# Moving constant row fills from the Pool engine to the Vector engine in a hand-synchronised linear-attention plus MoE kernel

A Trainium2 kernel in raw Bass, reviewed for correctness before it was run.

## The reference

~~~python
import numpy as np
import jax
import jax.numpy as jnp
def _softmax(x, axis=-1):
    return jax.nn.softmax(x, axis=axis)
def _gelu(x):
    return jax.nn.gelu(x, approximate=True)
def _silu(x):
    return jax.nn.silu(x)
def _sigmoid(x):
    return jax.nn.sigmoid(x)
def _layernorm(x, axis=-1, eps=1e-05):
    m = jnp.mean(x, axis=axis, keepdims=True)
    v = jnp.var(x, axis=axis, keepdims=True)
    return (x - m) / jnp.sqrt(v + eps)
def _scatter_add(tgt, idx, src, axis=0):
    return tgt.at[idx].add(src)
def _segment_sum(src, seg, n):
    return jax.ops.segment_sum(src, seg, n)
kernel_name = 'mk_seq_preln_d1_jaxref_r8_72a439'
def setup_inputs(seed: int=0):
    np.random.seed(seed)
    _w = jnp.asarray
    def _L0_attn_setup():
        import jax, jax.numpy as jnp
        import numpy as np
        B, N, D = (4, 512, 128)
        H, F = (16, 128)
        HD = D // H
        key = jax.random.key(seed)
        k1, k2, k3, k4, k5 = jax.random.split(key, 5)
        x = jax.random.normal(k1, (B, N, D), dtype=jnp.float32)
        W_qkv = jax.random.normal(k2, (3 * D, D), dtype=jnp.float32) * np.sqrt(2.0 / D)
        proj = jax.random.normal(k3, (H, HD, F), dtype=jnp.float32) / np.sqrt(HD)
        W_out = jax.random.normal(k4, (D, D), dtype=jnp.float32) * np.sqrt(2.0 / D)
        b_out = jnp.zeros((D,), dtype=jnp.float32)
        return {'x': x, 'W_qkv': W_qkv, 'proj': proj, 'W_out': W_out, 'b_out': b_out}
    _L0_attn_in = _L0_attn_setup()
    def _L0_ffn_setup():
        import jax, jax.numpy as jnp
        import numpy as np
        EMBED_DIM = 128
        HIDDEN_DIM = 512
        NUM_EXPERTS = 8
        TOP_K = 2
        key = jax.random.key(seed)
        ks = jax.random.split(key, 4)
        std1 = float(np.sqrt(2.0 / EMBED_DIM))
        std2 = float(np.sqrt(2.0 / HIDDEN_DIM))
        x = jax.random.normal(ks[0], (1, 256, EMBED_DIM), dtype=jnp.float32)
        w_router = jax.random.normal(ks[1], (EMBED_DIM, NUM_EXPERTS), dtype=jnp.float32) * 0.02
        w1 = jax.random.normal(ks[2], (NUM_EXPERTS, EMBED_DIM, HIDDEN_DIM), dtype=jnp.float32) * std1
        b1 = jnp.zeros((NUM_EXPERTS, HIDDEN_DIM), dtype=jnp.float32)
        w2 = jax.random.normal(ks[3], (NUM_EXPERTS, HIDDEN_DIM, EMBED_DIM), dtype=jnp.float32) * std2
        b2 = jnp.zeros((NUM_EXPERTS, EMBED_DIM), dtype=jnp.float32)
        return {'x': x, 'w_router': w_router, 'w1': w1, 'b1': b1, 'w2': w2, 'b2': b2}
    _L0_ffn_in = _L0_ffn_setup()
    _d = {'L0_attn_x': _L0_attn_in['x'], 'L0_attn_W_qkv': _L0_attn_in['W_qkv'], 'L0_attn_proj': _L0_attn_in['proj'], 'L0_attn_W_out': _L0_attn_in['W_out'], 'L0_attn_b_out': _L0_attn_in['b_out'], 'L0_ffn_w_router': _L0_ffn_in['w_router'], 'L0_ffn_w1': _L0_ffn_in['w1'], 'L0_ffn_b1': _L0_ffn_in['b1'], 'L0_ffn_w2': _L0_ffn_in['w2'], 'L0_ffn_b2': _L0_ffn_in['b2']}
    _x0 = _d['L0_attn_x']
    _d['L0_attn_x'] = jax.random.normal(jax.random.fold_in(jax.random.key(seed), 1), (8, 256, 128), dtype=_x0.dtype)
    del _x0
    return _d
def reference(L0_attn_x, L0_attn_W_qkv, L0_attn_proj, L0_attn_W_out, L0_attn_b_out, L0_ffn_w_router, L0_ffn_w1, L0_ffn_b1, L0_ffn_w2, L0_ffn_b2):
    def _L0_attn_ref(x, W_qkv, proj, W_out, b_out):
        import jax, jax.numpy as jnp
        import numpy as np
        B, N, D = (4, 512, 128)
        H, F = (16, 128)
        HD = D // H
        b, n, d = x.shape
        qkv = x @ W_qkv.T
        q, k, v = jnp.split(qkv, 3, axis=-1)
        reshp = lambda t: t.reshape(b, n, H, HD).transpose(0, 2, 1, 3)
        q, k, v = (reshp(q), reshp(k), reshp(v))
        q_p = jax.nn.elu(jnp.einsum('bhnd,hdf->bhnf', q, proj)) + 1.0
        k_p = jax.nn.elu(jnp.einsum('bhnd,hdf->bhnf', k, proj)) + 1.0
        kv = jnp.einsum('bhnf,bhnd->bhfd', k_p, v)
        attn = jnp.einsum('bhnf,bhfd->bhnd', q_p, kv)
        k_sum = k_p.sum(axis=2)
        z = 1.0 / (jnp.einsum('bhnf,bhf->bhn', q_p, k_sum) + 1e-08)
        attn = attn * z[..., None]
        attn = attn.transpose(0, 2, 1, 3).reshape(b, n, d)
        return attn @ W_out.T + b_out
    def _L0_ffn_ref(x, w_router, w1, b1, w2, b2):
        import jax, jax.numpy as jnp
        import numpy as np
        EMBED_DIM = 128
        HIDDEN_DIM = 512
        NUM_EXPERTS = 8
        TOP_K = 2
        orig_shape = x.shape
        xf = x.reshape(-1, EMBED_DIM)
        logits = xf @ w_router
        probs = jax.nn.softmax(logits, axis=-1)
        topk_w, topk_idx = jax.lax.top_k(probs, TOP_K)
        mask = jax.nn.one_hot(topk_idx, NUM_EXPERTS, dtype=xf.dtype)
        weights = jnp.sum(topk_w[..., None] * mask, axis=1)
        h = jnp.einsum('te,ieh->tih', xf, w1) + b1
        h = jax.nn.gelu(h)
        out = jnp.einsum('tih,ihe->tie', h, w2) + b2
        out = jnp.sum(out * weights[..., None], axis=1)
        return out.reshape(orig_shape)
    x = L0_attn_x
    x = x + _L0_attn_ref(_layernorm(x, axis=-1), L0_attn_W_qkv, L0_attn_proj, L0_attn_W_out, L0_attn_b_out)
    x = x + _L0_ffn_ref(_layernorm(x, axis=-1), L0_ffn_w_router, L0_ffn_w1, L0_ffn_b1, L0_ffn_w2, L0_ffn_b2)
    return x
_drawn_inputs = setup_inputs
def setup_inputs(seed=0):
    import zlib
    import numpy as np
    out = dict(_drawn_inputs(seed))
    spreads = {'L0_attn_b_out': (0.0, 0.1), 'L0_ffn_b1': (0.0, 0.377), 'L0_ffn_b2': (0.0, 0.378)}
    factors = {}
    for name, (base, spread) in spreads.items():
        noise = np.random.default_rng([zlib.crc32(name.encode()), seed]).standard_normal(out[name].shape)
        drawn = base * np.exp(spread * noise) if base else spread * noise
        out[name] = jnp.asarray(drawn.astype(out[name].dtype))
    for name, factor in factors.items():
        out[name] = (out[name] * factor).astype(out[name].dtype)
    return out
~~~

## The kernel before

This version failed with a data race:

~~~text
RaceCondition: Serialization hazard (Pool instruction with Q7 core 6 writing SBUF partitions 96-111 then Pool instruction with Q7 core 0 writing SBUF partitions 96-111): the earlier instruction is Pool instruction #6 and engine Pool is only synchronized with Pool instructions through #4 when the current instruction issues; two Q7 cores both reading, or both writing, the same 16 SBUF partitions at the same time can corrupt data and hang the Pool engine (seen on trn2 hardware). Make the Pool engine wait for the earlier instruction's completion before it issues the current one.
Earlier instruction:
I-226 :  PL Memset out=[dt.float32@half_neg_set:[[2, 128], [1, 2]]] mode=Const constant=3204448256  update:S[set_up]++1
Current instruction:
I-227 :  PL Memset out=[dt.float32@stack_set+393216:[[4096, 1], [1, 4096]]] mode=Const constant=1065353216  update:S[set_up]++1
~~~

~~~python
from contextlib import ExitStack
import concourse.bass as bass
from concourse import mybir
F32 = mybir.dt.float32
F32R = mybir.dt.float32r
U32 = mybir.dt.uint32
ALU = mybir.AluOpType
ACT = mybir.ActivationFunctionType
AX = mybir.AxisListType
P = 128
D = 128
B, N = 8, 256
T = B * N // P
TPB = N // P
H, HD, F = 16, 8, 128
G = 4
HG = H // G
KS = 97
U = 16
RING = 4
FR = 8
VW = HD + 1
E, HID = 8, 512
C = HID // P
GT = 512
NG = T * P // GT
EPS = 1e-5
def build(nc, x, wqkvT, proj3, woT, bout, wr, w1, b1, w2, b2, ident, expert_no, pick, out):
    with ExitStack() as ctx:
        def sb(name, shape, dt=F32):
            return ctx.enter_context(nc.sbuf_tensor(name, shape, dt))
        def ps(name, shape):
            return ctx.enter_context(nc.psum_tensor(name, shape, F32))
        def sem(name):
            return ctx.enter_context(nc.semaphore(name))
        ident_s = sb("ident_s", [P, P])
        wqkvT_s = sb("wqkvT_s", [D, 3 * D])
        woT_s = sb("woT_s", [D, D])
        bout_s = sb("bout_s", [1, D])
        ones_row = sb("ones_row", [1, P])
        proj_raw = sb("proj_raw", [96, H * F])
        proj_st = sb("proj_st", [KS, H * F], F32R)
        wr_s = sb("wr_s", [D, E])
        w1_s = sb("w1_s", [D, E, HID])
        w2_s = sb("w2_s", [P, E, C, D])
        b1_s = sb("b1_s", [P, E, C])
        b2_s = sb("b2_s", [E, D])
        expert_no_s = sb("expert_no_s", [P, E])
        pick_s = sb("pick_s", [E, E, P])
        half_neg = sb("half_neg", [P, 2])
        x_all = sb("x_all", [P, T, D])
        xn = sb("xn", [P, 2, TPB, D])
        stats = sb("stats", [P, 2, TPB, 6])
        mv = sb("mv", [P, 2, TPB, 2])
        rstd = sb("rstd", [P, 2, TPB])
        xnT = sb("xnT", [D, 2, N])
        qk_hi = sb("qk_hi", [D, 2, T * P], F32R)
        qk_lo = sb("qk_lo", [D, 2, T * P], F32R)
        v_ext = sb("v_ext", [P, T, H, VW])
        stack = sb("stack", [KS, 2, G, 2, N], F32R)
        exps = sb("exps", [P, RING, 512])
        feats = sb("feats", [P, FR, 512])
        kv = sb("kv", [F, 2, H * VW])
        rden = sb("rden", [P, TPB * H])
        attn = sb("attn", [P, TPB, D])
        attnT = sb("attnT", [D, N])
        x1 = sb("x1", [P, T, D])
        xn2 = sb("xn2", [P, TPB, D])
        xn2T = sb("xn2T", [D, T * P])
        lmax = sb("lmax", [P, T])
        lexp = sb("lexp", [P, T, E])
        lsum = sb("lsum", [P, T])
        probs = sb("probs", [P, T, E])
        top8 = sb("top8", [P, T, 8])
        topi = sb("topi", [P, T, 8], U32)
        topf = sb("topf", [P, T, 2])
        chosen = sb("chosen", [P, 2, T, E])
        gate = sb("gate", [P, T, E])
        gateT = sb("gateT", [E, T * P])
        gel = sb("gel", [P, 4, GT])
        gs = sb("gs", [P, 4, GT])
        yT = sb("yT", [D, GT])
        res = sb("res", [P, GT // P, D])
        feat_ps = ps("feat_ps", [P, RING, 512])
        ta_ps = ps("ta_ps", [P, 2, 256])
        qk_ps = ps("qk_ps", [P, 512])
        kvy_ps = ps("kvy_ps", [P, 512])
        at_ps = ps("at_ps", [P, 512])
        kv_p = kvy_ps[:, 0:H * VW]
        y_p = kvy_ps[:, 144:400]
        consts_in = sem("consts_in")
        projw_in = sem("projw_in")
        ffw_in = sem("ffw_in")
        x_in = sem("x_in")
        set_up = sem("set_up")
        proj_split = sem("proj_split")
        ln_stats = sem("ln_stats")
        ln_mv = sem("ln_mv")
        ln_veps = sem("ln_veps")
        ln_rstd = sem("ln_rstd")
        ln_xn = sem("ln_xn")
        xnT_ps = sem("xnT_ps")
        xnT_sb = sem("xnT_sb")
        qk_mm = sem("qk_mm")
        v_mm = sem("v_mm")
        hi_done = sem("hi_done")
        lo_done = sem("lo_done")
        v_done = sem("v_done")
        stack_in = sem("stack_in")
        feat_mm = sem("feat_mm")
        exp_done = sem("exp_done")
        feat_done = sem("feat_done")
        feat_used = sem("feat_used")
        kv_sb = sem("kv_sb")
        den_done = sem("den_done")
        rden_done = sem("rden_done")
        attn_done = sem("attn_done")
        attnT_ps = sem("attnT_ps")
        attnT_sb = sem("attnT_sb")
        y_mm = sem("y_mm")
        x1_done = sem("x1_done")
        l2_stats = sem("l2_stats")
        l2_mv = sem("l2_mv")
        l2_veps = sem("l2_veps")
        l2_rstd = sem("l2_rstd")
        l2_xn = sem("l2_xn")
        xn2T_ps = sem("xn2T_ps")
        xn2T_sb = sem("xn2T_sb")
        logit_mm = sem("logit_mm")
        route = sem("route")
        lexp_done = sem("lexp_done")
        gateT_ps = sem("gateT_ps")
        gateT_sb = sem("gateT_sb")
        hid_mm = sem("hid_mm")
        gelu_done = sem("gelu_done")
        wb_mm = sem("wb_mm")
        gs_done = sem("gs_done")
        ex_mm = sem("ex_mm")
        yT_sb = sem("yT_sb")
        back_ps = sem("back_ps")
        res_done = sem("res_done")
        stored = sem("stored")
        dve_met, pool_met, sp_met = sem("dve_met"), sem("pool_met"), sem("sp_met")
        lg_all = qk_ps[:, 0:T * E].rearrange("p (t e) -> p t e", e=E)
        block = ctx.enter_context(nc.Block())
        @block.sync
        def _(sp):
            xt = x.rearrange("(t p) d -> p t d", p=P)
            sp.dma_start(x_all[:, 0:4, :], xt[:, 0:4, :]).then_inc(x_in, 16)
            sp.dma_start(ident_s[:], ident).then_inc(consts_in, 16)
            sp.dma_start(wqkvT_s[:], wqkvT).then_inc(consts_in, 16)
            sp.dma_start(woT_s[:], woT).then_inc(consts_in, 16)
            sp.dma_start(bout_s[:], bout).then_inc(consts_in, 16)
            sp.dma_start(proj_raw[:], proj3).then_inc(projw_in, 16)
            sp.dma_start(x_all[:, 4:T, :], xt[:, 4:T, :]).then_inc(x_in, 16)
            sp.dma_start(wr_s[:], wr).then_inc(consts_in, 16)
            sp.dma_start(expert_no_s[:], expert_no).then_inc(consts_in, 16)
            sp.dma_start(pick_s[:], pick).then_inc(consts_in, 16)
            sp.dma_start(w1_s[:], w1.rearrange("e d h -> d e h")).then_inc(ffw_in, 16)
            sp.dma_start(w2_s[:], w2.rearrange("e (c p) d -> p e c d", p=P)).then_inc(ffw_in, 16)
            sp.dma_start(b1_s[:], b1).then_inc(ffw_in, 16)
            sp.dma_start(b2_s[:], b2).then_inc(ffw_in, 16)
            hi_v = qk_hi[:].bitcast(F32).rearrange("p s (b n) -> p s b n", n=N)
            lo_v = qk_lo[:].bitcast(F32).rearrange("p s (b n) -> p s b n", n=N)
            st = stack[:].bitcast(F32)
            def stack_batch(b, k):
                for g in range(G):
                    rows = slice(32 * g, 32 * g + 32)
                    for at, src in ((0, hi_v), (32, lo_v), (64, hi_v)):
                        sp.dma_start(st[at:at + 32, k, g, :, :], src[rows, :, b, :]).then_inc(stack_in, 16)
            for b in range(2):
                sp.wait_ge(hi_done, b + 1)
                sp.wait_ge(lo_done, b + 1)
                stack_batch(b, b)
            with sp.Fori(1, B // 2) as i:
                for k in range(2):
                    sp.wait_ge(feat_mm, i * (2 * U) + (k - 1) * U)
                    sp.sem_inc(sp_met)
                    sp.wait_ge(hi_done, i * 2 + (k + 1))
                    sp.sem_inc(sp_met)
                    sp.wait_ge(lo_done, i * 2 + (k + 1))
                    sp.sem_inc(sp_met)
                    hv = qk_hi[:].bitcast(F32).rearrange("p s (i k n) -> p s i k n", n=N, k=2)
                    lv = qk_lo[:].bitcast(F32).rearrange("p s (i k n) -> p s i k n", n=N, k=2)
                    for g in range(G):
                        rows = slice(32 * g, 32 * g + 32)
                        for at, src in ((0, hv), (32, lv), (64, hv)):
                            sp.dma_start(st[at:at + 32, k, g, :, :], src[rows, :, i, k, :]).then_inc(stack_in, 16)
            ot = out.rearrange("(g t p) d -> g p t d", p=P, t=GT // P)
            for g in range(NG):
                sp.wait_ge(res_done, g + 1)
                sp.dma_start(ot[g], res[:]).then_inc(stored, 16)
                sp.wait_ge(stored, 16 * (g + 1))
        @block.gpsimd
        def _(pool):
            pool.memset(ones_row[:], 1.0).then_inc(set_up, 1)
            pool.memset(half_neg[:], -0.5).then_inc(set_up, 1)
            pool.memset(stack[96:97, :, :, :, :].bitcast(F32), 1.0).then_inc(set_up, 1)
            pool.memset(proj_st[96:97, :].bitcast(F32), 1.0).then_inc(set_up, 1)
            pool.memset(v_ext[:, :, :, HD:VW], 1.0).then_inc(set_up, 1)
            pool.wait_ge(set_up, 5)
            def rstd_of(b, k, m_sem, v_sem, r_sem):
                pool.wait_ge(m_sem, b * 2 + 2)
                pool.sem_inc(pool_met)
                pool.tensor_scalar(rstd[:, k, :], mv[:, k, :, 1], EPS, None, ALU.add).then_inc(v_sem, 1)
                pool.wait_ge(v_sem, b + 1)
                pool.tensor_tensor(rstd[:, k, :], rstd[:, k, :], half_neg[:], ALU.pow).then_inc(r_sem, 1)
            with pool.Fori(0, B // 2) as i:
                for k in range(2):
                    rstd_of(i * 2 + k, k, ln_mv, ln_veps, ln_rstd)
            with pool.Fori(0, B // 2) as i:
                for k in range(2):
                    rstd_of(i * 2 + k, k, l2_mv, l2_veps, l2_rstd)
        def batches(eng, body):
            body(0, 0, True, False)
            with eng.Fori(0, 3) as i:
                body(i * 2 + 1, 1, True, True)
                body(i * 2 + 2, 0, True, True)
            body(7, 1, True, True)
            body(8, 0, False, True)
        x_v = x_all[:].rearrange("p (i k) d -> p i (k d)", k=2)
        x1_v = x1[:].rearrange("p (i k) d -> p i (k d)", k=2)
        xn2T_v = xn2T[:].rearrange("p (b n) -> p b n", n=N)
        def at(view, b):
            return view[:, b, :]
        @block.vector
        def _(dve):
            dve.wait_ge(projw_in, 16)
            dve.tensor_copy(proj_st[0:96, :], proj_raw[:]).then_inc(proj_split, 1)
            dve.wait_ge(proj_split, 1)
            dve.tensor_tensor(proj_st[64:96, :], proj_raw[64:96, :], proj_st[64:96, :].bitcast(F32),
                              ALU.subtract).then_inc(proj_split, 1)
            xs = x_all[:].rearrange("p (i k j) d -> p i k j d", k=2, j=TPB)
            hi_s = qk_hi[:].rearrange("p s (i k n) -> p s i k n", k=2, n=N)
            lo_s = qk_lo[:].rearrange("p s (i k n) -> p s i k n", k=2, n=N)
            def lo_part(b, i, k):
                dve.wait_ge(hi_done, b + 1)
                dve.tensor_tensor(lo_s[:, :, i, k, :], qk_ps[:].rearrange("p (s n) -> p s n", s=2),
                                  hi_s[:, :, i, k, :].bitcast(F32), ALU.subtract).then_inc(lo_done, 1)
            dve.wait_ge(x_in, 32)
            with dve.Fori(0, B // 2) as i:
                for k in range(2):
                    b = i * 2 + k
                    for j in range(TPB):
                        dve.bn_stats(stats[:, k, j, :], xs[:, i, k, j, :]).then_inc(ln_stats, 1)
                    for j in range(TPB):
                        dve.wait_ge(ln_stats, b * 2 + (j + 1))
                        dve.sem_inc(dve_met)
                        dve.bn_aggr(mv[:, k, j, :], stats[:, k, j, :]).then_inc(ln_mv, 1)
                    dve.wait_ge(ln_rstd, b + 1)
                    dve.wait_ge(xnT_ps, b)
                    for j in range(TPB):
                        dve.tensor_scalar(xn[:, k, j, :], xs[:, i, k, j, :], mv[:, k, j, 0:1], rstd[:, k, j:j + 1],
                                          ALU.subtract, ALU.mult).then_inc(ln_xn, 1)
                    lo_part(b, i, k)
            def body(b, k, units, tail):
                for u in range(U if units else 0):
                    dve.wait_ge(exp_done, b * U + (u + 1))
                    if not (isinstance(b, int) and b * U + u < FR):
                        dve.wait_ge(feat_used, b * U + (u + 1 - FR))
                    dve.scalar_tensor_tensor(out=feats[:, u % FR, :], in0=exps[:, u % RING, :], scalar=1.0,
                                             in1=feat_ps[:, u % RING, :], op0=ALU.min, op1=ALU.max
                                             ).then_inc(feat_done, 1)
                    if tail:
                        piece(b, k, u)
                if not units:
                    for u in range(U):
                        piece(b, k, u)
            def piece(b, k, u):
                kp = 1 - k
                ap = at_ps[:, 0:TPB * H * VW].rearrange("p (t v) -> p t v", v=VW)
                if u == 5:
                    dve.wait_ge(feat_used, b * U)
                    dve.tensor_scalar(rden[:], ap[:, :, HD], 1e-8, None, ALU.add).then_inc(den_done, 1)
                    dve.wait_ge(den_done, b)
                    dve.reciprocal(rden[:], rden[:]).then_inc(rden_done, 1)
                    dve.wait_ge(rden_done, b)
                    dve.tensor_tensor(attn[:].rearrange("p j (h d) -> p (j h) d", d=HD), ap[:, :, 0:HD],
                                      rden[:].rearrange("p (t o) -> p t o", o=1).to_broadcast((P, TPB * H, HD)),
                                      ALU.mult).then_inc(attn_done, 1)
                if u == 9:
                    dve.wait_ge(y_mm, b)
                    dve.tensor_tensor(at(x1_v, b - 1), y_p, at(x_v, b - 1), ALU.add).then_inc(x1_done, 1)
                    dve.wait_ge(x1_done, b)
                    dve.sem_inc(dve_met)
                    xv = at(x1_v, b - 1).rearrange("p (j d) -> p j d", j=TPB)
                    for j in range(TPB):
                        dve.bn_stats(stats[:, k, j, :], xv[:, j, :]).then_inc(l2_stats, 1)
                if u == 10:
                    for j in range(TPB):
                        dve.wait_ge(l2_stats, b * 2 + (j - 1))
                        dve.sem_inc(dve_met)
                        dve.bn_aggr(mv[:, kp, j, :], stats[:, k, j, :]).then_inc(l2_mv, 1)
                if u == 12:
                    dve.wait_ge(l2_rstd, b)
                    xv = at(x1_v, b - 1).rearrange("p (j d) -> p j d", j=TPB)
                    for j in range(TPB):
                        dve.tensor_scalar(xn2[:, j, :], xv[:, j, :], mv[:, kp, j, 0:1], rstd[:, kp, j:j + 1],
                                          ALU.subtract, ALU.mult).then_inc(l2_xn, 1)
            batches(dve, body)
            dve.wait_ge(logit_mm, T)
            step = 0
            def link(ins):
                nonlocal step
                step += 1
                ins.then_inc(route, 1)
                dve.wait_ge(route, step)
            link(dve.tensor_reduce(lmax[:], lg_all, AX.X, ALU.max))
            bc = lambda t: t.rearrange("p (t o) -> p t o", o=1).to_broadcast((P, T, E))
            link(dve.tensor_tensor(lexp[:], lg_all, bc(lmax[:]), ALU.subtract))
            dve.wait_ge(lexp_done, 1)
            link(dve.tensor_reduce(lsum[:], lexp[:], AX.X, ALU.add))
            link(dve.reciprocal(lsum[:], lsum[:]))
            link(dve.tensor_tensor(probs[:], lexp[:], bc(lsum[:]), ALU.mult))
            for t in range(T):
                ins = dve.max(top8[:, t, :], probs[:, t, :])
            link(ins)
            for t in range(T):
                ins = dve.max_index(topi[:, t, :], top8[:, t, :], probs[:, t, :])
            link(ins)
            link(dve.tensor_copy(topf[:], topi[:, :, 0:2]))
            en = expert_no_s[:].rearrange("p (o e) -> p o e", o=1).to_broadcast((P, T, E))
            for r in range(2):
                link(dve.tensor_tensor(chosen[:, r, :, :], en,
                                       topf[:, :, r:r + 1].to_broadcast((P, T, E)), ALU.is_equal))
            link(dve.tensor_tensor(chosen[:, 0, :, :], chosen[:, 0, :, :], chosen[:, 1, :, :], ALU.add))
            link(dve.tensor_tensor(gate[:], probs[:], chosen[:, 0, :, :], ALU.mult))
            dve.wait_ge(ffw_in, 64)
            for g in range(NG):
                n = g * E
                for e in range(E):
                    for c in range(C):
                        m = (n + e) * C + c
                        dve.wait_ge(gelu_done, m + 1)
                        dve.wait_ge(wb_mm, n + e + 1)
                        if m >= 4:
                            dve.wait_ge(ex_mm, m - 3)
                        dve.tensor_tensor(gs[:, c, :], gel[:, c, :], at_ps[:], ALU.mult).then_inc(gs_done, 1)
                dve.wait_ge(back_ps, g + 1)
                if g:
                    dve.wait_ge(stored, 16 * g)
                dve.tensor_tensor(res[:].rearrange("p t d -> p (t d)"), kvy_ps[:],
                                  x1[:, 4 * g:4 * g + 4, :].rearrange("p t d -> p (t d)"),
                                  ALU.add).then_inc(res_done, 1)
        @block.scalar
        def _(act):
            hi_s = qk_hi[:].rearrange("p s (i k n) -> p s i k n", k=2, n=N)
            v_s = v_ext[:].rearrange("p (i k j) h v -> p i k (j h) v", k=2, j=TPB)
            with act.Fori(0, B // 2) as i:
                for k in range(2):
                    b = i * 2 + k
                    act.wait_ge(xnT_ps, b + 1)
                    act.copy(xnT[:, k, :], ta_ps[:, 0, :]).then_inc(xnT_sb, 1)
                    act.wait_ge(qk_mm, b + 1)
                    act.copy(hi_s[:, :, i, k, :], qk_ps[:].rearrange("p (s n) -> p s n", s=2)).then_inc(hi_done, 1)
                    act.wait_ge(v_mm, b + 1)
                    act.copy(v_s[:, i, k, :, 0:HD],
                             ta_ps[:, 0, :].rearrange("p (t d) -> p t d", d=HD)).then_inc(v_done, 1)
            def body(b, k, units, tail):
                for u in range(U if units else 0):
                    if u == 12:
                        act.wait_ge(feat_used, b * U + 8)
                        act.copy(kv[:, k, :], kv_p).then_inc(kv_sb, 1)
                    act.wait_ge(feat_mm, b * U + (u + 1))
                    act.activation(exps[:, u % RING, :], feat_ps[:, u % RING, :], ACT.Exp,
                                   bias=-1.0).then_inc(exp_done, 1)
                    if tail:
                        piece(b, k, u)
                if not units:
                    for u in range(U):
                        piece(b, k, u)
            def piece(b, k, u):
                if u == 9:
                    act.wait_ge(attnT_ps, b)
                    act.copy(attnT[:], ta_ps[:, 1, :]).then_inc(attnT_sb, 1)
                if u == 15:
                    act.wait_ge(xn2T_ps, b)
                    act.copy(at(xn2T_v, b - 1), ta_ps[:, 1, :]).then_inc(xn2T_sb, 1)
            batches(act, body)
            act.wait_ge(route, 2)
            act.activation(lexp[:], lexp[:], ACT.Exp).then_inc(lexp_done, 1)
            act.wait_ge(ffw_in, 64)
            for g in range(NG):
                act.wait_ge(gateT_ps, g + 1)
                act.copy(gateT[:, g * GT:(g + 1) * GT], ta_ps[0:E, :, :].rearrange("p a n -> p (a n)")
                         ).then_inc(gateT_sb, 1)
            for g in range(NG):
                for e in range(E):
                    for c in range(C):
                        m = (g * E + e) * C + c
                        act.wait_ge(hid_mm, m + 1)
                        if m >= 4:
                            act.wait_ge(gs_done, m - 3)
                        act.activation(gel[:, c, :], feat_ps[:, c, :], ACT.Gelu_apprx_tanh,
                                       bias=b1_s[:, e, c:c + 1]).then_inc(gelu_done, 1)
                act.wait_ge(ex_mm, (g + 1) * E * C)
                act.copy(yT[:], qk_ps[:]).then_inc(yT_sb, 1)
        @block.tensor
        def _(pe):
            pe.wait_ge(consts_in, 16 * 7)
            pe.wait_ge(set_up, 5)
            with pe.Fori(0, B // 2) as i:
                for k in range(2):
                    b = i * 2 + k
                    pe.wait_ge(ln_xn, b * 2 + 2)
                    pe.wait_ge(v_done, b)
                    for j in range(TPB):
                        mm = pe.transpose(ta_ps[:, 0, j * P:(j + 1) * P], xn[:, k, j, :], ident_s[:])
                    mm.then_inc(xnT_ps, 1)
                    pe.wait_ge(xnT_sb, b + 1)
                    pe.wait_ge(lo_done, b)
                    for s in range(2):
                        mm = pe.matmul(qk_ps[:, s * N:(s + 1) * N], wqkvT_s[:, s * D:(s + 1) * D], xnT[:, k, :],
                                       start=True, stop=True)
                    mm.then_inc(qk_mm, 1)
                    for j in range(TPB):
                        mm = pe.matmul(ta_ps[:, 0, j * P:(j + 1) * P], xnT[:, k, j * P:(j + 1) * P],
                                       wqkvT_s[:, 2 * D:3 * D], start=True, stop=True)
                    mm.then_inc(v_mm, 1)
            pe.wait_ge(proj_split, 2)
            v_t = v_ext[:].rearrange("p (b j) h v -> p b (j h v)", j=TPB)
            def feature(b, k, u):
                slot = u % RING
                if u < 8:
                    g, j = u // 2, u % 2
                    mm = pe.matmul(feat_ps[:, slot, :], stack[:, k, g, 1, j * P:(j + 1) * P],
                                   proj_st[:, g * 512:(g + 1) * 512], start=True, stop=True)
                else:
                    for h in (2 * (u - 8), 2 * (u - 8) + 1):
                        mm = pe.matmul(feat_ps[:, slot, (h % 2) * N:(h % 2 + 1) * N],
                                       proj_st[:, h * F:(h + 1) * F], stack[:, k, h // HG, 0, :],
                                       start=True, stop=True)
                mm.then_inc(feat_mm, 1)
            def kv_group(b, k, g):
                for h in range(HG * g, HG * g + HG):
                    for j in range(TPB):
                        f = feats[:, (2 * g + j) % FR, (h % HG) * F:(h % HG + 1) * F]
                        v0 = (j * H + h) * VW
                        mm = pe.matmul(kvy_ps[:, h * VW:(h + 1) * VW], f, v_t[:, b, v0:v0 + VW],
                                       start=(j == 0), stop=(j == TPB - 1))
                mm.then_inc(feat_used, 2)
            def attn_unit(k, m):
                for h in (2 * m, 2 * m + 1):
                    for j in range(TPB):
                        f = feats[:, (8 + m) % FR, (h % 2) * N + j * P:(h % 2) * N + (j + 1) * P]
                        o = (j * H + h) * VW
                        mm = pe.matmul(at_ps[:, o:o + VW], f, kv[:, k, h * VW:(h + 1) * VW], start=True, stop=True)
                mm.then_inc(feat_used, 1)
            def body(b, k, units, tail):
                if units:
                    pe.wait_ge(stack_in, b * (12 * 16) + 12 * 16)
                for u in range(U):
                    if units:
                        if not (isinstance(b, int) and b * U + u < RING):
                            pe.wait_ge(feat_done, b * U + (u + 1 - RING))
                        feature(b, k, u)
                        if u in (5, 7, 9, 11):
                            g = (u - 5) // 2
                            pe.wait_ge(feat_done, b * U + (2 * g + 2))
                            kv_group(b, k, g)
                        if u >= 12:
                            if u == 12:
                                pe.wait_ge(kv_sb, b + 1)
                                if not (isinstance(b, int) and b == 0):
                                    pe.wait_ge(attn_done, b)
                            pe.wait_ge(feat_done, b * U + (u - 3))
                            attn_unit(k, u - 12)
                    if tail and u < 4:
                        pe.wait_ge(feat_done, b * U + (u - 3))
                        attn_unit(1 - k, u + 4)
                    if tail and u == 8:
                        pe.wait_ge(attn_done, b)
                        if not (isinstance(b, int) and b == 1):
                            pe.wait_ge(xn2T_sb, b - 1)
                        for j in range(TPB):
                            mm = pe.transpose(ta_ps[:, 1, j * P:(j + 1) * P], attn[:, j, :], ident_s[:])
                        mm.then_inc(attnT_ps, 1)
                    if tail and u == 11:
                        pe.wait_ge(attnT_sb, b)
                        for j in range(TPB):
                            yo = kvy_ps[:, 144 + j * D:144 + (j + 1) * D]
                            pe.matmul(yo, attnT[:, j * P:(j + 1) * P], woT_s[:], start=True, stop=False)
                            mm = pe.matmul(yo, ones_row[:], bout_s[:], start=False, stop=True)
                        mm.then_inc(y_mm, 1)
                    if tail and u == 15:
                        pe.wait_ge(l2_xn, b * 2)
                        for j in range(TPB):
                            mm = pe.transpose(ta_ps[:, 1, j * P:(j + 1) * P], xn2[:, j, :], ident_s[:])
                        mm.then_inc(xn2T_ps, 1)
            batches(pe, body)
            pe.wait_ge(xn2T_sb, B)
            for t in range(T):
                mm = pe.matmul(qk_ps[:, t * E:(t + 1) * E], xn2T[:, t * P:(t + 1) * P], wr_s[:], start=True, stop=True)
                mm.then_inc(logit_mm, 1)
            pe.wait_ge(route, 12)
            for g in range(NG):
                if g:
                    pe.wait_ge(gateT_sb, g)
                for t in range(4):
                    mm = pe.transpose(ta_ps[0:E, t // 2, (t % 2) * P:(t % 2 + 1) * P], gate[:, 4 * g + t, :], ident_s[:])
                mm.then_inc(gateT_ps, 1)
            pe.wait_ge(gateT_sb, NG)
            pe.wait_ge(ffw_in, 64)
            def up(m):
                g, e, c = m // (E * C), m // C % E, m % C
                if m >= 4:
                    pe.wait_ge(gelu_done, m - 3)
                pe.matmul(feat_ps[:, c, :], w1_s[:, e, c * P:(c + 1) * P], xn2T[:, g * GT:(g + 1) * GT],
                          start=True, stop=True).then_inc(hid_mm, 1)
            def down(m):
                g, e, c = m // (E * C), m // C % E, m % C
                if m % (E * C) == 0:
                    if g:
                        pe.wait_ge(yT_sb, g)
                    pe.matmul(qk_ps[:], b2_s[:], gateT[:, g * GT:(g + 1) * GT], start=True, stop=False)
                if c == 0:
                    if m:
                        pe.wait_ge(gs_done, m)
                    pe.matmul(at_ps[:], pick_s[:, e, :], gateT[:, g * GT:(g + 1) * GT], start=True,
                              stop=True).then_inc(wb_mm, 1)
                pe.wait_ge(gs_done, m + 1)
                pe.matmul(qk_ps[:], w2_s[:, e, c, :], gs[:, c, :], start=False,
                          stop=(m % (E * C) == E * C - 1), skip_group_check=True).then_inc(ex_mm, 1)
            M = NG * E * C
            for m in range(M + 4):
                if m < M:
                    up(m)
                if m >= 4:
                    down(m - 4)
                    if (m - 3) % (E * C) == 0:
                        g = (m - 3) // (E * C) - 1
                        pe.wait_ge(yT_sb, g + 1)
                        if g:
                            pe.wait_ge(res_done, g)
                        for t in range(4):
                            mm = pe.transpose(kvy_ps[:, t * P:(t + 1) * P], yT[:, t * P:(t + 1) * P], ident_s[:])
                        mm.then_inc(back_ps, 1)
_OUT = (B, N, D)
def kernel(L0_attn_x, L0_attn_W_qkv, L0_attn_proj, L0_attn_W_out, L0_attn_b_out, L0_ffn_w_router,
           L0_ffn_w1, L0_ffn_b1, L0_ffn_w2, L0_ffn_b2):
    import numpy as np
    import concourse.bacc as bacc
    from concourse.bass_utils import run_bass_kernel_spmd
    proj = np.asarray(L0_attn_proj)
    proj3 = np.zeros((3, HG, HD, G, HG, F), proj.dtype)
    for j in range(HG):
        proj3[:, j, :, :, j, :] = proj.reshape(G, HG, HD, F)[:, j].transpose(1, 0, 2)
    pick = np.zeros((E, E, P), np.float32)
    for e in range(E):
        pick[e, e, :] = 1.0
    arrays = {
        "x": np.asarray(L0_attn_x).reshape(T * P, D),
        "wqkvT": np.asarray(L0_attn_W_qkv).T,
        "proj3": proj3.reshape(96, H * F),
        "woT": np.asarray(L0_attn_W_out).T,
        "bout": np.asarray(L0_attn_b_out).reshape(1, D),
        "wr": np.asarray(L0_ffn_w_router),
        "w1": np.asarray(L0_ffn_w1),
        "b1": np.asarray(L0_ffn_b1).reshape(E, C, P).transpose(2, 0, 1),
        "w2": np.asarray(L0_ffn_w2),
        "b2": np.asarray(L0_ffn_b2),
        "ident": np.eye(P, dtype=np.float32),
        "expert_no": np.tile(np.arange(E, dtype=np.float32), (P, 1)),
        "pick": pick,
    }
    arrays = {k: np.ascontiguousarray(v) for k, v in arrays.items()}
    nc = bacc.Bacc("TRN2", target_bir_lowering=False, num_devices=1)
    args = [nc.dram_tensor(k, v.shape, mybir.dt.from_np(v.dtype), kind="ExternalInput").ap() for k, v in arrays.items()]
    out = nc.dram_tensor("out", (T * P, D), F32, kind="ExternalOutput").ap()
    build(nc, *args, out)
    r = run_bass_kernel_spmd(nc, [arrays], core_ids=[0])
    return r.results[0]["out"].reshape(B, N, D)
~~~

## The change

The kernel computes a pre-norm linear-attention layer and a top-2 mixture-of-experts layer in raw engine programs, with explicit semaphores and software-pipelined batches. The ones rows at partition 96 of `stack` and `proj_st` supply the +1 of `elu + 1` through the feature matmul. The change fills those two rows from the Vector engine, so Pool keeps only fills whose partitions map to the same Q7 cores each time. The `set_up` total stays at five, so the existing waits still cover every constant.

~~~diff
--- before.py
+++ after.py
@@ -194,10 +194,8 @@
         @block.gpsimd
         def _(pool):
             pool.memset(ones_row[:], 1.0).then_inc(set_up, 1)
             pool.memset(half_neg[:], -0.5).then_inc(set_up, 1)
-            pool.memset(stack[96:97, :, :, :, :].bitcast(F32), 1.0).then_inc(set_up, 1)
-            pool.memset(proj_st[96:97, :].bitcast(F32), 1.0).then_inc(set_up, 1)
             pool.memset(v_ext[:, :, :, HD:VW], 1.0).then_inc(set_up, 1)
             pool.wait_ge(set_up, 5)
             def rstd_of(b, k, m_sem, v_sem, r_sem):
                 pool.wait_ge(m_sem, b * 2 + 2)
@@ -224,8 +222,10 @@
         def at(view, b):
             return view[:, b, :]
         @block.vector
         def _(dve):
+            dve.memset(stack[96:97, :, :, :, :].bitcast(F32), 1.0).then_inc(set_up, 1)
+            dve.memset(proj_st[96:97, :].bitcast(F32), 1.0).then_inc(set_up, 1)
             dve.wait_ge(projw_in, 16)
             dve.tensor_copy(proj_st[0:96, :], proj_raw[:]).then_inc(proj_split, 1)
             dve.wait_ge(proj_split, 1)
             dve.tensor_tensor(proj_st[64:96, :], proj_raw[64:96, :], proj_st[64:96, :].bitcast(F32),
~~~

## The check

The check is the build for the chip, then a run in the instruction-level simulator with its race detector on. The run must end, and the outputs must be finite and agree with the reference within bounds. The ways it can end:

A. it passes
B. a data race: two accesses to the same memory (SBUF, PSUM or DRAM) that nothing orders, a PSUM bank conflict among them
C. a semaphore race: a wait that different increments can meet, or an increment or clear that is not ordered with a wait and can change what the wait sees
D. deadlock or hang: instructions wait on each other for ever, whether the build finds the cycle, the simulator stops, or the run times out
E. NaN or inf turns up in an output or on the way
F. wrong values: finite, but they differ from the reference by more than the check allows
G. a read of memory that was never written or still holds another tile's data, or an access out of bounds
H. the build refuses the kernel: no space, an operand or instruction that the hardware rules do not allow, or a check of the builder such as low-precision accumulation
I. the chip stops the program with an error

## The review, before the run

**Changed lines.** Pool now runs three memsets: `ones_row` (partition 0), `half_neg` and `v_ext` (all 128 partitions). Partition 0 is served by core 0 in all three, so the reported cross-core overlap is gone.

`set_up` receives 3 increments from Pool and 2 from DVE. Both waits ask for 5, the full total, so the wait is unambiguous and cannot hang. DVE's row 96 is disjoint from the later `proj_st[0:96]` copy and from the DMAs, which write rows 0–95. PE reads both rows only after `set_up` 5. A start at partition 96 is legal on DVE, and 1.0 is exact in the rounded format.

**Checked and found safe**
- Space: SBUF is about 201 KiB per partition and PSUM is exactly 8 banks. The previous version already built.
- LN1/QKV loop: `ta_ps` passes PE→ACT→PE through `xnT_sb` and `v_done`. `qk_ps` passes PE→ACT→DVE→PE through `hi_done` and `lo_done`.
- `feats`: unit u waits `feat_used` ≥ 16b+u−7. The `kv_group` calls add 2 four times and the attention units add 1 eight times, giving 16 per batch.
- `feat_ps` and `exps` rings: PE waits for unit u−4 in `feat_done`.
- `at_ps`: DVE reads at u=5, and PE rewrites at u=12 after `attn_done`.
- `ta_ps[:, 1]`: `attnT_sb` and `xn2T_sb` order its two uses.
- Router chain: 12 links, and PE waits `route` 12.
- FFN: the `gel`, `gs`, `at_ps`, `qk_ps`, `yT` and `res` reuse waits all line up, and no cycle was found.
- Algebra: min(exp p, 1) max (p+1) is elu+1. The hi/lo split, block-diagonal `proj3`, `pick` broadcast and output layout are right.

**Least trusted: the bank of `kvy_ps`.** `kv_p` is columns 0:144 and `y_p` is 144:400 of one 2 KiB bank, both on all 128 partitions. Take body(1), the first with a tail.

At u=11 PE runs `kv_group(3)`, whose `mm.then_inc(feat_used, 2)` brings the count to 16b+8 = 24. In the same u, PE then waits `attnT_sb`, which ACT raised back at u=9. It immediately issues the four output-projection matmuls into `kvy_ps[:, 144 + j * D:...]`.

ACT at u=12 does `act.wait_ge(feat_used, b * U + 8)` and then `act.copy(kv[:, k, :], kv_p)`. That wait is met by `kv_group(3)`, before the projection matmuls. ACT never waits for `y_mm`, and PE's wait on `kv_sb` comes only at u=12, after those matmuls.

So a TensorE write and a ScalarE read of the same bank and quadrants are unordered. They also start from the same event, so they are likely to overlap in time. Disjoint columns do not help: the Trainium skill's PSUM page says the collision is per bank and quadrant, whatever the address.

DVE's `y_p` read after `y_mm` is likewise unordered with ACT's `kv_p` read. Body(0) has no tail, so it does not show this.

**Second suspicion: `stack_in`.** Twelve DMAs per batch add 192, and PE waits 192(b+1). SP issues batch 1 after only `hi_done` and `lo_done`, without waiting for batch 0 to land. Batch b+1 likewise waits only for `hi_done`, `lo_done` and batch b−1's matmuls.

The increments of 24 DMAs can therefore mix, and 192 need not mean that batch 0 is complete. The Trainium skill's DMA page warns against two in-flight DMAs sharing a semaphore. If the detector does not credit queue order, this shows at body(0), either as a semaphore race or as an unordered stack read.

**Remaining risk.** The Pool `ALU.pow` path and the long register-valued waits were not exercised by the earlier run. They look consistent.

Chances: A 12%, B 58%, C 17%, D 3%, E 1%, F 3%, G 2%, H 3%, I 1%.

Forecast: B

## The result

The version failed with a semaphore race.

~~~text
SemaphoreRace: PE (I-2116) waits for semaphore $118 stack_in >= 192, which can be met by SP (I-68) (incremented it to 16), SP (I-69) (incremented it to 32), SP (I-70) (incremented it to 48), SP (I-71) (incremented it to 64), SP (I-72) (incremented it to 80), SP (I-73) (incremented it to 96), SP (I-74) (incremented it to 112), SP (I-75) (incremented it to 128), SP (I-76) (incremented it to 144), SP (I-77) (incremented it to 160), SP (I-78) (incremented it to 176), SP (I-79) (incremented it to 192) and also by SP (I-82) (incremented it to 208), SP (I-83) (incremented it to 224), SP (I-84) (incremented it to 240), SP (I-85) (incremented it to 256), SP (I-86) (incremented it to 272), SP (I-87) (incremented it to 288), SP (I-88) (incremented it to 304), SP (I-89) (incremented it to 320), SP (I-90) (incremented it to 336), SP (I-91) (incremented it to 352), SP (I-92) (incremented it to 368), SP (I-93) (incremented it to 384): on hardware the wait may pass after either.
~~~

## The repair

A later version passed the same check. Against the failing version:

~~~diff
--- before.py
+++ after.py
@@ -84,10 +84,10 @@
         feat_ps = ps("feat_ps", [P, RING, 512])
         ta_ps = ps("ta_ps", [P, 2, 256])
         qk_ps = ps("qk_ps", [P, 512])
-        kvy_ps = ps("kvy_ps", [P, 512])
+        kv_ps = ps("kv_ps", [P, 512])
         at_ps = ps("at_ps", [P, 512])
-        kv_p = kvy_ps[:, 0:H * VW]
-        y_p = kvy_ps[:, 144:400]
+        kv_p = kv_ps[:, 0:H * VW]
+        y_p = qk_ps[:, 0:TPB * D]
         consts_in = sem("consts_in")
         projw_in = sem("projw_in")
         ffw_in = sem("ffw_in")
@@ -106,7 +106,7 @@
         hi_done = sem("hi_done")
         lo_done = sem("lo_done")
         v_done = sem("v_done")
-        stack_in = sem("stack_in")
+        stack_in = [sem("stack_in_even"), sem("stack_in_odd")]
         feat_mm = sem("feat_mm")
         exp_done = sem("exp_done")
         feat_done = sem("feat_done")
@@ -167,7 +167,7 @@
                 for g in range(G):
                     rows = slice(32 * g, 32 * g + 32)
                     for at, src in ((0, hi_v), (32, lo_v), (64, hi_v)):
-                        sp.dma_start(st[at:at + 32, k, g, :, :], src[rows, :, b, :]).then_inc(stack_in, 16)
+                        sp.dma_start(st[at:at + 32, k, g, :, :], src[rows, :, b, :]).then_inc(stack_in[k], 16)
             for b in range(2):
                 sp.wait_ge(hi_done, b + 1)
                 sp.wait_ge(lo_done, b + 1)
@@ -185,7 +185,7 @@
                     for g in range(G):
                         rows = slice(32 * g, 32 * g + 32)
                         for at, src in ((0, hv), (32, lv), (64, hv)):
-                            sp.dma_start(st[at:at + 32, k, g, :, :], src[rows, :, i, k, :]).then_inc(stack_in, 16)
+                            sp.dma_start(st[at:at + 32, k, g, :, :], src[rows, :, i, k, :]).then_inc(stack_in[k], 16)
             ot = out.rearrange("(g t p) d -> g p t d", p=P, t=GT // P)
             for g in range(NG):
                 sp.wait_ge(res_done, g + 1)
@@ -210,12 +210,12 @@
                 for k in range(2):
                     rstd_of(i * 2 + k, k, l2_mv, l2_veps, l2_rstd)
         def batches(eng, body):
-            body(0, 0, True, False)
-            with eng.Fori(0, 3) as i:
-                body(i * 2 + 1, 1, True, True)
-                body(i * 2 + 2, 0, True, True)
-            body(7, 1, True, True)
-            body(8, 0, False, True)
+            body(0, 0, 0, True, False)
+            with eng.Fori(0, B // 2 - 1) as i:
+                body(i * 2 + 1, 1, i, True, True)
+                body(i * 2 + 2, 0, i + 1, True, True)
+            body(B - 1, 1, B // 2 - 1, True, True)
+            body(B, 0, B // 2, False, True)
         x_v = x_all[:].rearrange("p (i k) d -> p i (k d)", k=2)
         x1_v = x1[:].rearrange("p (i k) d -> p i (k d)", k=2)
         xn2T_v = xn2T[:].rearrange("p (b n) -> p b n", n=N)
@@ -253,7 +253,7 @@
                         dve.tensor_scalar(xn[:, k, j, :], xs[:, i, k, j, :], mv[:, k, j, 0:1], rstd[:, k, j:j + 1],
                                           ALU.subtract, ALU.mult).then_inc(ln_xn, 1)
                     lo_part(b, i, k)
-            def body(b, k, units, tail):
+            def body(b, k, r, units, tail):
                 for u in range(U if units else 0):
                     dve.wait_ge(exp_done, b * U + (u + 1))
                     if not (isinstance(b, int) and b * U + u < FR):
@@ -339,7 +339,7 @@
                 dve.wait_ge(back_ps, g + 1)
                 if g:
                     dve.wait_ge(stored, 16 * g)
-                dve.tensor_tensor(res[:].rearrange("p t d -> p (t d)"), kvy_ps[:],
+                dve.tensor_tensor(res[:].rearrange("p t d -> p (t d)"), kv_ps[:],
                                   x1[:, 4 * g:4 * g + 4, :].rearrange("p t d -> p (t d)"),
                                   ALU.add).then_inc(res_done, 1)
         @block.scalar
@@ -356,7 +356,7 @@
                     act.wait_ge(v_mm, b + 1)
                     act.copy(v_s[:, i, k, :, 0:HD],
                              ta_ps[:, 0, :].rearrange("p (t d) -> p t d", d=HD)).then_inc(v_done, 1)
-            def body(b, k, units, tail):
+            def body(b, k, r, units, tail):
                 for u in range(U if units else 0):
                     if u == 12:
                         act.wait_ge(feat_used, b * U + 8)
@@ -436,7 +436,7 @@
                     for j in range(TPB):
                         f = feats[:, (2 * g + j) % FR, (h % HG) * F:(h % HG + 1) * F]
                         v0 = (j * H + h) * VW
-                        mm = pe.matmul(kvy_ps[:, h * VW:(h + 1) * VW], f, v_t[:, b, v0:v0 + VW],
+                        mm = pe.matmul(kv_ps[:, h * VW:(h + 1) * VW], f, v_t[:, b, v0:v0 + VW],
                                        start=(j == 0), stop=(j == TPB - 1))
                 mm.then_inc(feat_used, 2)
             def attn_unit(k, m):
@@ -446,9 +446,9 @@
                         o = (j * H + h) * VW
                         mm = pe.matmul(at_ps[:, o:o + VW], f, kv[:, k, h * VW:(h + 1) * VW], start=True, stop=True)
                 mm.then_inc(feat_used, 1)
-            def body(b, k, units, tail):
+            def body(b, k, r, units, tail):
                 if units:
-                    pe.wait_ge(stack_in, b * (12 * 16) + 12 * 16)
+                    pe.wait_ge(stack_in[k], r * (12 * 16) + 12 * 16)
                 for u in range(U):
                     if units:
                         if not (isinstance(b, int) and b * U + u < RING):
@@ -478,7 +478,7 @@
                     if tail and u == 11:
                         pe.wait_ge(attnT_sb, b)
                         for j in range(TPB):
-                            yo = kvy_ps[:, 144 + j * D:144 + (j + 1) * D]
+                            yo = qk_ps[:, j * D:(j + 1) * D]
                             pe.matmul(yo, attnT[:, j * P:(j + 1) * P], woT_s[:], start=True, stop=False)
                             mm = pe.matmul(yo, ones_row[:], bout_s[:], start=False, stop=True)
                         mm.then_inc(y_mm, 1)
@@ -520,7 +520,7 @@
                               stop=True).then_inc(wb_mm, 1)
                 pe.wait_ge(gs_done, m + 1)
                 pe.matmul(qk_ps[:], w2_s[:, e, c, :], gs[:, c, :], start=False,
-                          stop=(m % (E * C) == E * C - 1), skip_group_check=True).then_inc(ex_mm, 1)
+                          stop=(m % (E * C) == E * C - 1)).then_inc(ex_mm, 1)
             M = NG * E * C
             for m in range(M + 4):
                 if m < M:
@@ -533,7 +533,7 @@
                         if g:
                             pe.wait_ge(res_done, g)
                         for t in range(4):
-                            mm = pe.transpose(kvy_ps[:, t * P:(t + 1) * P], yT[:, t * P:(t + 1) * P], ident_s[:])
+                            mm = pe.transpose(kv_ps[:, t * P:(t + 1) * P], yT[:, t * P:(t + 1) * P], ident_s[:])
                         mm.then_inc(back_ps, 1)
 _OUT = (B, N, D)
 def kernel(L0_attn_x, L0_attn_W_qkv, L0_attn_proj, L0_attn_W_out, L0_attn_b_out, L0_ffn_w_router,
~~~

## Why

**The fault.** One semaphore, `stack_in`, counts the DMAs of every batch. In the failing version, `stack_batch` issues 4 × 3 = 12 DMAs per batch, each ending in `.then_inc(stack_in, 16)`, which adds 192 per batch. PE opens each batch with `pe.wait_ge(stack_in, b * (12 * 16) + 12 * 16)`. For `body(0, 0, True, False)` that is a wait for 192.

Before batch 1, SP waits only for `sp.wait_ge(hi_done, b + 1)` and `sp.wait_ge(lo_done, b + 1)`. Those show that batch 1's q and k are split. They do not show that batch 0's DMAs have landed or that PE has passed its wait. PE also reaches that wait only after its whole QKV loop over eight batches, so all 24 DMAs can be in flight or finished by then.

The tool's two lists match this. I-68 to I-79 are twelve increments from 16 to 192, and I-82 to I-93 are twelve more from 208 to 384. These are the two trips of `for b in range(2)`. DMAs need not finish in issue order, so part of batch 1 plus part of batch 0 can also add up to 192.

Later batches have the same opening. For batch b = 2i + k, `sp.wait_ge(feat_mm, i * (2 * U) + (k - 1) * U)` asks for 16(b − 1). That proves the feature matmuls of batches 0 to b − 2 are done and says nothing of PE's wait for batch b − 1. The message names only PE's wait for 192, not these later ones.

**Relation to the change under review.** The two moved memsets play no part. The `stack_in` lines are identical in the version before, whose run stopped at the Pool hazard first. This run no longer reports that hazard.

**What the repair does.** `stack_in` becomes two semaphores indexed by `k`, both `then_inc` sites use `stack_in[k]`, and PE waits `pe.wait_ge(stack_in[k], r * (12 * 16) + 12 * 16)`. Here `r` counts earlier batches of the same parity, passed in by `batches`: 0, then `i` and `i + 1`, then `B // 2 - 1`.

Batches b and b − 2 now share a semaphore. SP issues batch b only after `feat_mm` reaches 16(b − 1). PE raises that count with matmuls that follow its wait for batch b − 2. So while a wait is pending, only the twelve DMAs it needs can still add to its semaphore. This is a cure: the order is now real, and the full count again means that all twelve have landed.

**What does not bear on this message.** These are the move of `y_p` and `yo` to `qk_ps`, the rename to `kv_ps`, the spelling of loop bounds through `B`, and the removal of `skip_group_check=True`. The DVE and ACT bodies only take the extra argument `r`.

The bank move does remove another exposure that can be read from the code. In the old layout ACT's `act.copy(kv[:, k, :], kv_p)` and PE's output projection shared a bank with nothing ordering them. The first trip with a tail is body(1), after the wait that failed.

**Not settled.** No run shows whether the old bank layout would have been reported next. Whether the semaphore lines alone would pass was not run either. Nothing shown says why `skip_group_check` was dropped.

## On a chip

It could do harm on a chip: PE could start the feature matmuls while some `stack` rows are not yet written or still hold an earlier batch, and give wrong values without an error. This rests on the Trainium skill's page "DMA: Bandwidth & Descriptors", which reports stale partitions on trn2 when two DMAs in flight shared one semaphore; for this kernel it was not run. The code suggests it would be rare, since each batch's DMAs are issued well before PE waits for them.

## The review in hindsight

The review named the cause but chose another letter. Its second suspicion says "The increments of 24 DMAs can therefore mix, and 192 need not mean that batch 0 is complete." That is the fault reported, with the right numbers, yet C got 17% against 58% for B.

Two steps went wrong. The first was leaving the matter open with "If the detector does not credit queue order". The DMA page the review had just cited says completion is not FIFO per issuing engine, and the SP code has no wait on batch 0's DMAs between the two `stack_batch` calls. A wait that different increments can meet is case C as worded.

The second was not comparing when the two faults come up. The review itself wrote "Body(0) has no tail, so it does not show this" about the bank conflict, and "this shows at body(0)" about `stack_in`. The question was how the run fails first, and PE's wait for 192 stands at the top of `body` in batch 0, ahead of any output-projection matmul.

The bank reading of `kvy_ps` follows from the code, and the repair separates those banks, but no run shown confirms it.

## What to carry to other kernels

When a producer issues DMAs for several batches on one semaphore, ask for each wait whether the next batch's increments can start before that wait has passed and with nothing to show the producer that the earlier batch's DMAs have landed; if they can, the count does not say which batch has landed. Give each buffer in flight its own semaphore, and check that a reuse of that semaphore is gated by something the consumer does after its previous wait. When two faults are suspected, place both in execution order, because the check reports the one it reaches first. A change that clears one message may only uncover an older fault in lines it never touched.
